# Stage schedule of the two-layer pipelined transformer kernel: placement of the second layer's q/k strip copy across turns

A Trainium2 kernel in raw Bass, reviewed for correctness before it was run.

## The reference

~~~python
import numpy as np
import jax
import jax.numpy as jnp
def _softmax(x, axis=-1):
    return jax.nn.softmax(x, axis=axis)
def _gelu(x):
    return jax.nn.gelu(x, approximate=True)
def _silu(x):
    return jax.nn.silu(x)
def _sigmoid(x):
    return jax.nn.sigmoid(x)
def _layernorm(x, axis=-1, eps=1e-05):
    m = jnp.mean(x, axis=axis, keepdims=True)
    v = jnp.var(x, axis=axis, keepdims=True)
    return (x - m) / jnp.sqrt(v + eps)
def _scatter_add(tgt, idx, src, axis=0):
    return tgt.at[idx].add(src)
def _segment_sum(src, seg, n):
    return jax.ops.segment_sum(src, seg, n)
kernel_name = 'mk_prb_d2_jaxref_r8_fe89d1'
def setup_inputs(seed: int=0):
    np.random.seed(seed)
    _w = jnp.asarray
    def _L0_attn_setup():
        import jax, jax.numpy as jnp
        import numpy as np
        import math
        B, S, HID, H = (2, 256, 128, 16)
        D = HID // H
        def _get_slopes(n):
            start = 2 ** (-2 ** (-(math.log2(n) - 3)))
            return np.array([start * 2 ** (-i) for i in range(n)], dtype=np.float32)
        key = jax.random.key(seed)
        ks = jax.random.split(key, 9)
        sc = 1.0 / math.sqrt(HID)
        return {'x': jax.random.normal(ks[0], (B, S, HID), dtype=jnp.float32), 'Wq': jax.random.normal(ks[1], (HID, HID), dtype=jnp.float32) * sc, 'bq': jnp.zeros((HID,), dtype=jnp.float32), 'Wk': jax.random.normal(ks[2], (HID, HID), dtype=jnp.float32) * sc, 'bk': jnp.zeros((HID,), dtype=jnp.float32), 'Wv': jax.random.normal(ks[3], (HID, HID), dtype=jnp.float32) * sc, 'bv': jnp.zeros((HID,), dtype=jnp.float32), 'Wo': jax.random.normal(ks[4], (HID, HID), dtype=jnp.float32) * sc, 'bo': jnp.zeros((HID,), dtype=jnp.float32), 'slopes': jnp.asarray(_get_slopes(H))}
    _L0_attn_in = _L0_attn_setup()
    def _L0_ffn_setup():
        import jax, jax.numpy as jnp
        import numpy as np
        TOP_K = 2
        def _swiglu_mlp(x, wgu, wd, inter):
            gu = x @ wgu
            a = jax.nn.silu(gu[:, :inter]) * gu[:, inter:]
            return a @ wd
        key = jax.random.key(seed)
        ks = jax.random.split(key, 6)
        H, I, E = (128, 352, 8)
        B, S = (2, 128)
        w = 0.02
        return {'x': jax.random.normal(ks[0], (B, S, H), jnp.float32), 'gate_w': jax.random.normal(ks[1], (H, E), jnp.float32) * w, 'base_wgu': jax.random.normal(ks[2], (H, 2 * I), jnp.float32) * w, 'base_wd': jax.random.normal(ks[3], (I, H), jnp.float32) * w, 'exp_wgu': jax.random.normal(ks[4], (E, H, 2 * I), jnp.float32) * w, 'exp_wd': jax.random.normal(ks[5], (E, I, H), jnp.float32) * w}
    _L0_ffn_in = _L0_ffn_setup()
    def _L1_attn_setup():
        import jax, jax.numpy as jnp
        import numpy as np
        import math
        NUM_HEADS = 16
        def _alibi_bias(L, num_heads):
            slopes = jnp.power(2.0, jnp.linspace(-4.0, -0.3, num_heads))
            pos = jnp.arange(L, dtype=jnp.float32)
            return -(slopes[:, None] * pos[None, :])
        key = jax.random.key(seed)
        ks = jax.random.split(key, 9)
        B, L, D = (2, 256, 128)
        s = 0.02
        return {'x': jax.random.normal(ks[0], (B, L, D), dtype=jnp.float32), 'Wq': jax.random.normal(ks[1], (D, D), dtype=jnp.float32) * s, 'bq': jax.random.normal(ks[2], (D,), dtype=jnp.float32) * s, 'Wk': jax.random.normal(ks[3], (D, D), dtype=jnp.float32) * s, 'bk': jax.random.normal(ks[4], (D,), dtype=jnp.float32) * s, 'Wv': jax.random.normal(ks[5], (D, D), dtype=jnp.float32) * s, 'bv': jax.random.normal(ks[6], (D,), dtype=jnp.float32) * s, 'Wo': jax.random.normal(ks[7], (D, D), dtype=jnp.float32) * s, 'bo': jax.random.normal(ks[8], (D,), dtype=jnp.float32) * s}
    _L1_attn_in = _L1_attn_setup()
    def _L1_ffn_setup():
        import jax, jax.numpy as jnp
        import numpy as np
        B, S, K, N = (8, 1024, 128, 128)
        key = jax.random.key(seed)
        k1, k2, k3, k4 = jax.random.split(key, 4)
        x = jax.random.normal(k1, (B, S, K), dtype=jnp.float32)
        CB = jnp.clip(jnp.round(jax.random.normal(k2, (N, K), dtype=jnp.float32) * 42.0), -127.0, 127.0)
        SCB = jax.random.uniform(k3, (N,), dtype=jnp.float32, minval=0.5, maxval=2.0)
        bias = jax.random.normal(k4, (N,), dtype=jnp.float32) * 0.02
        return {'x': x, 'CB': CB, 'SCB': SCB, 'bias': bias}
    _L1_ffn_in = _L1_ffn_setup()
    _d = {'L0_attn_x': _L0_attn_in['x'], 'L0_attn_Wq': _L0_attn_in['Wq'], 'L0_attn_bq': _L0_attn_in['bq'], 'L0_attn_Wk': _L0_attn_in['Wk'], 'L0_attn_bk': _L0_attn_in['bk'], 'L0_attn_Wv': _L0_attn_in['Wv'], 'L0_attn_bv': _L0_attn_in['bv'], 'L0_attn_Wo': _L0_attn_in['Wo'], 'L0_attn_bo': _L0_attn_in['bo'], 'L0_attn_slopes': _L0_attn_in['slopes'], 'L0_ffn_gate_w': _L0_ffn_in['gate_w'], 'L0_ffn_base_wgu': _L0_ffn_in['base_wgu'], 'L0_ffn_base_wd': _L0_ffn_in['base_wd'], 'L0_ffn_exp_wgu': _L0_ffn_in['exp_wgu'], 'L0_ffn_exp_wd': _L0_ffn_in['exp_wd'], 'L1_attn_Wq': _L1_attn_in['Wq'], 'L1_attn_bq': _L1_attn_in['bq'], 'L1_attn_Wk': _L1_attn_in['Wk'], 'L1_attn_bk': _L1_attn_in['bk'], 'L1_attn_Wv': _L1_attn_in['Wv'], 'L1_attn_bv': _L1_attn_in['bv'], 'L1_attn_Wo': _L1_attn_in['Wo'], 'L1_attn_bo': _L1_attn_in['bo'], 'L1_ffn_CB': _L1_ffn_in['CB'], 'L1_ffn_SCB': _L1_ffn_in['SCB'], 'L1_ffn_bias': _L1_ffn_in['bias']}
    _x0 = _d['L0_attn_x']
    _d['L0_attn_x'] = jax.random.normal(jax.random.fold_in(jax.random.key(seed), 1), (32, 256, 128), dtype=_x0.dtype)
    del _x0
    return _d
def reference(L0_attn_x, L0_attn_Wq, L0_attn_bq, L0_attn_Wk, L0_attn_bk, L0_attn_Wv, L0_attn_bv, L0_attn_Wo, L0_attn_bo, L0_attn_slopes, L0_ffn_gate_w, L0_ffn_base_wgu, L0_ffn_base_wd, L0_ffn_exp_wgu, L0_ffn_exp_wd, L1_attn_Wq, L1_attn_bq, L1_attn_Wk, L1_attn_bk, L1_attn_Wv, L1_attn_bv, L1_attn_Wo, L1_attn_bo, L1_ffn_CB, L1_ffn_SCB, L1_ffn_bias):
    def _L0_attn_ref(x, Wq, bq, Wk, bk, Wv, bv, Wo, bo, slopes):
        import jax, jax.numpy as jnp
        import numpy as np
        import math
        B, S, HID, H = (2, 256, 128, 16)
        D = HID // H
        def _get_slopes(n):
            start = 2 ** (-2 ** (-(math.log2(n) - 3)))
            return np.array([start * 2 ** (-i) for i in range(n)], dtype=np.float32)
        b, s, hid = x.shape
        h = slopes.shape[0]
        d = hid // h
        q = (x @ Wq.T + bq).reshape(b, s, h, d).transpose(0, 2, 1, 3)
        k = (x @ Wk.T + bk).reshape(b, s, h, d).transpose(0, 2, 1, 3)
        v = (x @ Wv.T + bv).reshape(b, s, h, d).transpose(0, 2, 1, 3)
        scores = jnp.einsum('bhqd,bhkd->bhqk', q, k) / jnp.sqrt(jnp.float32(d))
        pos = jnp.arange(s)
        dist = (pos[None, :] - pos[:, None]).astype(x.dtype)
        scores = scores + slopes[None, :, None, None] * dist[None, None]
        attn = jax.nn.softmax(scores, axis=-1)
        ctx = jnp.einsum('bhqk,bhkd->bhqd', attn, v)
        ctx = ctx.transpose(0, 2, 1, 3).reshape(b, s, hid)
        return ctx @ Wo.T + bo
    def _L0_ffn_ref(x, gate_w, base_wgu, base_wd, exp_wgu, exp_wd):
        import jax, jax.numpy as jnp
        import numpy as np
        TOP_K = 2
        def _swiglu_mlp(x, wgu, wd, inter):
            gu = x @ wgu
            a = jax.nn.silu(gu[:, :inter]) * gu[:, inter:]
            return a @ wd
        orig_shape = x.shape
        H = orig_shape[-1]
        I = base_wd.shape[0]
        E = gate_w.shape[1]
        xt = x.reshape(-1, H)
        T = xt.shape[0]
        base_y = _swiglu_mlp(xt, base_wgu, base_wd, I)
        logits = xt @ gate_w
        probs = jax.nn.softmax(logits.astype(jnp.float32), axis=-1)
        topw, topi = jax.lax.top_k(probs, TOP_K)
        topw = topw / jnp.sum(topw, axis=-1, keepdims=True)
        topw = topw.astype(x.dtype)
        cw = jnp.zeros((T, E), x.dtype).at[jnp.arange(T)[:, None], topi].add(topw)
        out = base_y
        for e in range(E):
            ye = _swiglu_mlp(xt, exp_wgu[e], exp_wd[e], I)
            out = out + cw[:, e:e + 1] * ye
        return out.reshape(orig_shape)
    def _L1_attn_ref(x, Wq, bq, Wk, bk, Wv, bv, Wo, bo):
        import jax, jax.numpy as jnp
        import numpy as np
        import math
        NUM_HEADS = 16
        def _alibi_bias(L, num_heads):
            slopes = jnp.power(2.0, jnp.linspace(-4.0, -0.3, num_heads))
            pos = jnp.arange(L, dtype=jnp.float32)
            return -(slopes[:, None] * pos[None, :])
        B, L, D = x.shape
        H = NUM_HEADS
        hd = D // H
        scale = math.sqrt(hd)
        def proj(W, b):
            return (jnp.einsum('bld,ed->ble', x, W) + b).reshape(B, L, H, hd)
        q = proj(Wq, bq)
        k = proj(Wk, bk)
        v = proj(Wv, bv)
        scores = jnp.einsum('bqhd,bkhd->bhqk', q, k) / scale
        bias = _alibi_bias(L, H)
        scores = scores + bias[None, :, None, :]
        attn = jax.nn.softmax(scores, axis=-1)
        out = jnp.einsum('bhqk,bkhd->bqhd', attn, v).reshape(B, L, D)
        return jnp.einsum('bld,ed->ble', out, Wo) + bo
    def _L1_ffn_ref(x, CB, SCB, bias):
        import jax, jax.numpy as jnp
        import numpy as np
        B, S, K, N = (8, 1024, 128, 128)
        out = jnp.einsum('bsk,nk->bsn', x, CB)
        out = out * (SCB * (1.0 / 127.0)) + bias
        return out
    x = L0_attn_x
    xn = _layernorm(x, axis=-1)
    x = x + _L0_attn_ref(xn, L0_attn_Wq, L0_attn_bq, L0_attn_Wk, L0_attn_bk, L0_attn_Wv, L0_attn_bv, L0_attn_Wo, L0_attn_bo, L0_attn_slopes) + _L0_ffn_ref(xn, L0_ffn_gate_w, L0_ffn_base_wgu, L0_ffn_base_wd, L0_ffn_exp_wgu, L0_ffn_exp_wd)
    xn = _layernorm(x, axis=-1)
    x = x + _L1_attn_ref(xn, L1_attn_Wq, L1_attn_bq, L1_attn_Wk, L1_attn_bk, L1_attn_Wv, L1_attn_bv, L1_attn_Wo, L1_attn_bo) + _L1_ffn_ref(xn, L1_ffn_CB, L1_ffn_SCB, L1_ffn_bias)
    return x
_drawn_inputs = setup_inputs
def setup_inputs(seed=0):
    import zlib
    import numpy as np
    out = dict(_drawn_inputs(seed))
    spreads = {'L0_attn_bq': (0.0, 2.0),
     'L0_attn_bk': (0.0, 2.0),
     'L0_attn_bv': (0.0, 0.45),
     'L0_attn_bo': (0.0, 0.399)}
    factors = {'L0_ffn_gate_w': 8.0,
     'L0_ffn_base_wgu': 6.1,
     'L0_ffn_base_wd': 6.134,
     'L0_ffn_exp_wgu': 8.0,
     'L0_ffn_exp_wd': 8.0,
     'L1_attn_Wq': 8.0,
     'L1_attn_bq': 8.0,
     'L1_attn_Wk': 8.0,
     'L1_attn_bk': 64.0,
     'L1_attn_Wv': 8.0,
     'L1_attn_bv': 8.0,
     'L1_attn_Wo': 8.0,
     'L1_attn_bo': 22.135,
     'L1_ffn_bias': 22.637}
    for name, (base, spread) in spreads.items():
        noise = np.random.default_rng([zlib.crc32(name.encode()), seed]).standard_normal(out[name].shape)
        drawn = base * np.exp(spread * noise) if base else spread * noise
        out[name] = jnp.asarray(drawn.astype(out[name].dtype))
    for name, factor in factors.items():
        out[name] = (out[name] * factor).astype(out[name].dtype)
    return out
~~~

## The kernel before

This version passed the check below.

Parts that the change does not touch are left out, as marked.

~~~python
import numpy as np
from contextlib import ExitStack
import concourse.bass as bass
from concourse import mybir
BATCHES, SEQ, HID = 32, 256, 128
HEADS = 16
HEAD_DIM = HID // HEADS
INTER = 352
EXPERTS = 8
MLPS = EXPERTS + 1
QT = SEQ // 128
FT = -(-INTER // 128)
F_ROWS = [min(128, INTER - 128 * f) for f in range(FT)]
UNITS = MLPS * FT
TURNS = BATCHES
EPS = 1e-5
DEPTH = 3
X_SCALE = 16.0
W_SCALE = 64.0
A_SCALE = 16.0
QK_SCALE = 32.0
SIGMA = QK_SCALE * QK_SCALE
GU_SCALE = X_SCALE * W_SCALE
Y_SCALE = A_SCALE * W_SCALE
STRIP = 64
PARTS = 8
MAX_ROW = PARTS * (HEAD_DIM - 1) + 3
HANDOVER = 15
def unit_of(w):
    u = (w - HANDOVER) % UNITS
    return u // FT, u % FT
ATTENTION = {
    0: ([], [("pv", 1, 3)], [("norm", 0, 0)]),
    1: ([("norm_ctx", 1, 3)], [], []),
    2: ([("max", 1, 0)], [("ctxT", 1, 0)], [("xn", 0, 0), ("exp", 0, 0)]),
    3: ([("max", 1, 1)], [("out", 1, 0)], [("exp", 0, 1)]),
    4: ([], [("pv", 0, 0)], [("hold", 1, 0), ("xT", 0, 0)]),
    5: ([("max", 1, 2)], [("exp", 0, 2)], [("norm_ctx", 0, 0)]),
    6: ([("max", 1, 3)], [("exp", 0, 3)], [("qk", 0, 0)]),
    7: ([], [("pv", 0, 1)], [("split_qk", 0, 0), ("v", 1, 0)]),
    8: ([("max", 1, 4)], [("exp", 0, 4)], [("norm_ctx", 0, 1), ("strips", 0, 0)]),
    9: ([("max", 1, 5)], [("exp", 0, 5)], [("router", 0, 0)]),
    10: ([], [("pv", 0, 2)], [("e2", 0, 0), ("split_x", 0, 0)]),
    11: ([("max", 1, 6)], [("exp", 0, 6)], [("norm_ctx", 0, 2), ("cw", 0, 0)]),
    12: ([("max", 1, 7)], [("exp", 0, 7)], []),
    13: ([("maxT", 1, 0)], [("pv", 0, 3)], [("strips2", 0, 0)]),
    14: ([("norm_ctx", 0, 3)], [], []),
    15: ([("max", 0, 0)], [("ctxT", 0, 0)], [("exp", 1, 0)]),
    16: ([("max", 0, 1)], [("exp", 1, 1)], [("v", 0, 0), ("keep_x", 0, 0)]),
    17: ([], [("pv", 1, 0)], []),
    18: ([("max", 0, 2)], [("exp", 1, 2)], [("norm_ctx", 1, 0)]),
    19: ([("max", 0, 3)], [("out", 0, 0)], [("exp", 1, 3), ("start", 0, 0), ("load", 0, 0), ("norm", 1, 0)]),
    20: ([], [("pv", 1, 1)], [("xn", 1, 0)]),
    21: ([("max", 0, 4)], [("exp", 1, 4)], [("norm_ctx", 1, 1), ("xT", 1, 0)]),
    22: ([("max", 0, 5)], [("exp", 1, 5)], [("qk", 1, 0)]),
    23: ([], [("pv", 1, 2)], [("split_qk", 1, 0)]),
    24: ([("max", 0, 6)], [("exp", 1, 6)], [("norm_ctx", 1, 2), ("strips", 1, 0)]),
    25: ([("max", 0, 7)], [("exp", 1, 7)], [("dense", 1, 0)]),
    26: ([("strips2", 1, 0)], [], [("maxT", 0, 0)]),
}
def order_of_stages():
    s = []
    for w in range(UNITS):
        before = [(w - k) % UNITS for k in range(4)]
        early, middle, late = ATTENTION[w]
        if unit_of(before[3])[1] == FT - 1:
            s.append(("y_read", 0, before[3]))
        up, gate = ("up", 0, w), ("gate_u", 0, before[1])
        s += [up, gate] if w else [gate, up]
        s += [("tanh", 0, w)] + early + [("gate_g", 0, w), ("high", 0, before[1]), ("low", 0, before[1])]
        s += middle + [("down", 0, before[2])] + late
    return s
STAGES = order_of_stages()
PIPE = ("up", "high", "tanh", "gate_g", "gate_u", "low", "down", "y_read")
def ahead_of_turns():
    keep, window = [], 0
    for s in STAGES:
        kind, l, n = s
        if kind in ("up",):
            window = n
        if kind in PIPE:
            u = (n - HANDOVER) % UNITS
            if n >= HANDOVER and window >= HANDOVER:
                keep.append(s)
        elif kind == "max" and l == 0:
            keep.append(s)
        elif l == 0 and kind in ("maxT", "norm", "xn", "xT", "qk", "split_qk", "router", "e2", "cw", "strips", "strips2", "v", "start", "load", "split_x", "keep_x"):
            keep.append(s)
    return keep
TAIL = [("pv", 1, 3), ("norm_ctx", 1, 3), ("ctxT", 1, 0), ("out", 1, 0)]
FIRST = ahead_of_turns()
LAST = [s for s in STAGES if s[1] == 1 and s[0] in ("max", "exp", "pv", "norm_ctx", "ctxT", "out", "hold", "v", "maxT")]
END = TAIL
PROGRAMS = {"first": FIRST, "turn": STAGES, "last": LAST, "end": END}
MISC = ("xT", "qk", "v", "router", "maxT", "pv", "norm_ctx", "ctxT", "out", "dense")
RANK = {name: {s: n for n, s in enumerate(p)} for name, p in PROGRAMS.items()}
LINKS = {"norm": 2, "router": 3, "cw": 5, "norm_ctx": 1, "split_x": 1}
class Signal:
    def __init__(self, sem, signals):
        self.sem, self.signals = sem, signals
        self.done, total = {}, {}
        for name, program in PROGRAMS.items():
            count, self.done[name] = 0, {}
            for s in program:
                count += signals(s)
                self.done[name][s] = count
            total[name] = count
        self.per = total["turn"]
        self.prime = self.per - total["first"]
        after_loop = self.per * (TURNS + 1)
        self.base = {"first": self.prime, "last": after_loop, "end": after_loop + total["last"]}
        self.total = after_loop + total["last"] + total["end"]
    def before(self, turn, here):
        return self.at(turn, here, here, self.signals(here))
    def at(self, turn, here, stage, short=0):
        name = turn if isinstance(turn, str) else "turn"
        rank = RANK[name]
        this = stage in rank and rank[stage] <= rank[here]
        if isinstance(turn, str):
            return self.base[name] + (self.done[name][stage] - short if this else 0)
        return (turn + (1 if this else 0)) * self.per + (self.done[name][stage] - short)
def of(*kinds, layer=None, number=1):
    return lambda s: number if s[0] in kinds and layer in (None, s[1]) else 0
def build(nc, x, w_gu, w_down, w_sq, cb, gate, b_col, b_row, slopes, parts, k_rows, ident_in, iota_in, out):
    f32, f16, u32 = mybir.dt.float32, mybir.dt.float16, mybir.dt.uint32
    ALU, ACT, AX = mybir.AluOpType, mybir.ActivationFunctionType, mybir.AxisListType
    with ExitStack() as ctx:
        def sb(name, shape, dt=f32):
            return ctx.enter_context(nc.sbuf_tensor(name, shape, dt))
        def sem(name):
            return ctx.enter_context(nc.semaphore(name))
        wgu32 = sb("wgu32", [128, MLPS * 2 * INTER])
        wd32 = sb("wd32", [128, MLPS * FT * 128])
        wgu = sb("wgu", [128, 2, MLPS, 2, INTER], f16)
        wd = sb("wd", [128, 2, MLPS, FT, 128], f16)
        wsq = sb("wsq", [128, 8, 128])
        cbs = sb("cbs", [128, 128])
        gates = sb("gates", [128, EXPERTS])
        bcol = sb("bcol", [128, 6])
        bcols = sb("bcols", [128, 4])
        brow = sb("brow", [128, 4, QT, 128])
        bv_cols = sb("bv_cols", [128, 2, 128])
        ident = sb("ident", [128, 128])
        iota = sb("iota", [128, EXPERTS])
        slope32, slope_rest = sb("slope32", [128, 2, HEADS // 2]), sb("slope_rest", [128, 2, HEADS // 2])
        slope_part, slope_row = sb("slope_part", [128, 3, 2, HEADS // 2], f16), sb("slope_row", [128, 2, HEADS // 2])
        part_mask = sb("part_mask", [128, 3])
        x_in = sb("x_in", [128, QT, HID])
        acc = sb("acc", [128, QT, HID])
        x_mid = sb("x_mid", [128, QT, HID])
        res1 = sb("res1", [128, QT, HID])
        res_hold = sb("res_hold", [128, QT, HID])
        y_out = sb("y_out", [128, QT, HID])
        x16 = [sb("x16_late", [128, 2, SEQ], f16), sb("x16_early", [128, 2, SEQ], f16)]
        both = lambda name, shape, dt=f32: [sb(f"{name}{l}", shape, dt) for l in (0, 1)]
        stats, mv, rstd = both("stats", [128, QT, 6]), both("mv", [128, QT, 2]), both("rstd", [128, QT])
        var = both("var", [128, QT])
        minus_half = sb("minus_half", [128, QT])
        xn, xs = both("xn", [128, QT, HID]), both("xs", [128, SEQ])
        qk32, qk16 = both("qk32", [128, 2, SEQ]), both("qk16", [128, 2, 2, SEQ], f16)
        strips1, strips2 = both("strips1_", [128, 2, HEADS // 2, SEQ], f16), both("strips2_", [128, 2, HEADS // 2, SEQ], f16)
        V = both("V", [128, QT, HEADS, 32])
        row_max, max_t = both("row_max", [128, QT, HEADS]), both("max_t", [HEADS, SEQ], f16)
        ctx_n, ctx_t = both("ctx_n", [128, QT, HID]), both("ctx_t", [128, SEQ])
        prob = sb("prob", [128, 2, QT, 2, 2, SEQ])
        pv_sb = sb("pv_sb", [128, 2, SEQ])
        rden = sb("rden", [128, QT, 4])
        tanh_sb, gated = sb("tanh_sb", [128, FT, SEQ]), sb("gated", [128, FT, SEQ])
        a32 = sb("a32", [128, DEPTH, SEQ])
        a16 = sb("a16", [128, DEPTH, 2, SEQ], f16)
        y_sb = sb("y_sb", [128, QT, HID])
        logit = sb("logit", [128, QT, EXPERTS])
        top = sb("top", [128, QT, 8])
        topi = sb("topi", [128, QT, 8], u32)
        topf = sb("topf", [128, QT, 2])
        gap, e2, den = sb("gap", [128, QT]), sb("e2", [128, QT]), sb("den", [128, QT])
        w12 = sb("w12", [128, QT, 2])
        pick = sb("pick", [128, 2, QT, EXPERTS])
        cw = sb("cw", [128, QT, EXPERTS])
        ps_max = ctx.enter_context(nc.psum_tensor("ps_max", [128, 2, 2, SEQ], f32))
        ps_exp = ctx.enter_context(nc.psum_tensor("ps_exp", [128, 2, 2, SEQ], f32))
        ps_gu = [ctx.enter_context(nc.psum_tensor(f"ps_gu{n}", [128, 2, SEQ], f32)) for n in (0, 1)]
        ps_y = ctx.enter_context(nc.psum_tensor("ps_y", [128, 512], f32))
        ps_misc = ctx.enter_context(nc.psum_tensor("ps_misc", [128, 512], f32))
        scratch = [nc.dram_tensor(f"scratch{l}", [2, 2, 128, SEQ], f16, kind="Internal").ap() for l in (0, 1)]
        consts_in, weights_in, x_first = sem("consts_in"), sem("weights_in"), sem("x_first")
        cleared, rows_in = sem("cleared"), sem("rows_in")
        bv_spread, bv_out, biases_ready, weights_split = sem("bv_spread"), sem("bv_out"), sem("biases_ready"), sem("weights_split")
        by_stage = []
        def signal(name, *kinds, layer=None, number=1):
            by_stage.append(Signal(sem(name), of(*kinds, layer=layer, number=number)))
            return by_stage[-1]
        misc_full = signal("misc_full", *MISC)
        misc_out = signal("misc_out", *MISC)
        max_full = signal("max_full", "max", number=2)
        max_used = signal("max_used", "max", number=2)
        exp_full = signal("exp_full", "exp")
        exp_used = signal("exp_used", "exp")
        gu_full = signal("gu_full", "up")
        tanh_done = signal("tanh_done", "tanh")
        gated_done = signal("gated_done", "gate_g")
        a_done = signal("a_done", "gate_u")
        hi_done = signal("hi_done", "high")
        lo_done = signal("lo_done", "low")
        y_full = Signal(sem("y_full"), lambda s: int(s[0] == "down" and unit_of(s[2])[1] == FT - 1))
        by_stage.append(y_full)
        y_read = signal("y_read", "y_read")
        y_added = signal("y_added", "y_read")
        acc_set = signal("acc_set", "start")
        cw_set = signal("cw_set", "start")
        x_loaded = signal("x_loaded", "load", number=16)
        var_done = signal("var_done", "norm")
        rstd_done = signal("rstd_done", "norm")
        res_set = signal("res_set", "norm", layer=1)
        held = signal("held", "hold")
        normed = signal("normed", "xn")
        x_split = signal("x_split", "split_x")
        x_kept = signal("x_kept", "keep_x")
        qk_high = signal("qk_high", "split_qk")
        qk_low = signal("qk_low", "split_qk")
        qk_written = signal("qk_written", "split_qk", number=16)
        qk_read = [signal(f"qk_read{l}", "strips", layer=l, number=96) for l in (0, 1)]
        copied = [signal(f"copied{l}", "strips2", layer=l, number=16) for l in (0, 1)]
        max_read = [signal(f"max_read{l}", "maxT", layer=l, number=32) for l in (0, 1)]
        gap_ready = signal("gap_ready", "router")
        e2_ready = signal("e2_ready", "e2")
        stored = signal("stored", "out", layer=1, number=16)
        dve_link = Signal(sem("dve_link"), lambda s: LINKS.get(s[0], 0))
        by_stage.append(dve_link)
        CONSTS = 16 * 9
        def run(engine, stage):
            for s in FIRST:
                stage(*s, "first")
            for g in by_stage:
                engine.wait_ge(g.sem, g.per)
            with engine.Fori(0, TURNS) as i:
                for s in STAGES:
                    stage(*s, i)
            for g in by_stage:
                engine.wait_ge(g.sem, g.base["last"])
            for s in LAST:
                stage(*s, "last")
            for g in by_stage:
                engine.wait_ge(g.sem, g.base["end"])
            for s in END:
                stage(*s, "end")
        block = ctx.enter_context(nc.Block())
        @block.sync
        def _(sp):
            for g in by_stage:
                if g.prime:
                    sp.sem_inc(g.sem, g.prime)
            for dst, src in ((wsq[:, :, :], w_sq), (gates[:, :], gate), (bcol[:, :], b_col), (ident[:, :], ident_in),
                             (iota[:, :], iota_in), (brow[:, :, :, :], b_row), (cbs[:, :], cb), (slope32[:, :, :], slopes),
                             (part_mask[:, :], parts)):
                sp.dma_start(dst, src).then_inc(consts_in, 16)
            sp.dma_start(x_in[:, :, :], x[0]).then_inc(x_first, 16)
            sp.dma_start(wgu32[:, :], w_gu).then_inc(weights_in, 16)
            sp.dma_start(wd32[:, :], w_down).then_inc(weights_in, 16)
            for l in (0, 1):
                for strips in (strips1[l], strips2[l]):
                    sp.dma_start(strips[:, 1, :, :], k_rows).then_inc(rows_in, 16)
            def number(value):
# ... lines 264 to 270 left out
            def stage(kind, l, n, turn):
# ... lines 272 to 279 left out
                elif kind == "strips":
                    through = number(max_full.at(turn, here, ("max", l, 7)))
                    written, kept = number(qk_written.at(turn, here, ("split_qk", l, 0))), number(copied[l].at(turn, here, ("strips2", l, 0)))
                    sp.wait_ge(max_full.sem, through)
                    sp.wait_ge(copied[l].sem, kept)
                    sp.wait_ge(qk_written.sem, written)
                    for side, halves in ((0, (0, 0, 1)), (1, (0, 1, 0))):
                        for r, half in enumerate(halves):
                            sp.dma_start(strips1[l][r:128:PARTS, side, :, :],
                                         scratch[l][half, side].rearrange("(g p) t -> p g t", p=16)).then_inc(qk_read[l].sem, 16)
                elif kind == "strips2":
                    through, there = number(exp_full.at(turn, here, ("exp", l, 7))), number(qk_read[l].at(turn, here, ("strips", l, 0)))
                    sp.wait_ge(exp_full.sem, through)
                    sp.wait_ge(qk_read[l].sem, there)
                    sp.dma_start(strips2[l][:, :, :, :], strips1[l][:, :, :, :]).then_inc(copied[l].sem, 16)
                elif kind == "maxT":
                    there, copy = number(misc_out.at(turn, here, here)), number(copied[l].at(turn, here, ("strips2", l, 0)))
                    sp.wait_ge(misc_out.sem, there)
                    sp.wait_ge(copied[l].sem, copy)
                    for j in (0, 1):
                        row = STRIP * j + MAX_ROW
                        sp.dma_start(strips2[l][row:row + 1, 0, :, :], max_t[l][j:HEADS:2, :]).then_inc(max_read[l].sem, 16)
                elif kind == "out" and l == 1:
                    wait_first(misc_out, turn, here, here)
# ... lines 304 to 342 left out
        def _(act):
            act.wait_ge(biases_ready, 1)
            def stage(kind, l, n, turn):
# ... lines 346 to 365 left out
                elif kind == "exp":
                    act.wait_ge(exp_full.sem, exp_full.at(turn, here, here))
                    nc.scalar.activation(prob[:, n // 2 % 2, n % 2], ps_exp[:, :, :, :], ACT.Exp,
                                         scale=1.0 / SIGMA).then_inc(exp_used.sem, 1)
                elif kind in ("xT", "qk", "v", "maxT", "pv", "ctxT"):
                    act.wait_ge(misc_full.sem, misc_full.at(turn, here, here))
                    if kind == "xT":
# ... lines 373 to 378 left out
                    elif kind == "v":
                        last = nc.scalar.activation(V[l][:, :, :, 0:HEAD_DIM],
                                                    ps_misc[:, 0:QT * HID].rearrange("p (t h d) -> p t h d", t=QT, d=HEAD_DIM),
                                                    ACT.Copy, scale=1.0 / X_SCALE)
                    elif kind == "maxT":
                        last = nc.scalar.activation(max_t[l][:, :], ps_misc[0:HEADS, 0:SEQ], ACT.Copy, scale=-1.0 / SIGMA)
                    elif kind == "pv":
# ... lines 386 to 394 left out
        def _(dve):
            def number(value):
                return value if isinstance(value, int) else dve.to_reg(value)
            def stage(kind, l, n, turn):
# ... lines 399 to 476 left out
                elif kind == "cw":
# ... lines 478 to 486 left out
                    link(nc.vector.tensor_tensor(pick[:, 0], pick[:, 0], pick[:, 1], ALU.add))
                elif kind == "norm_ctx":
                    dve.wait_ge(misc_full.sem, misc_full.at(turn, here, here))
                    src = ps_misc[:, 0:SEQ].rearrange("p (t c m) -> p t c m", t=QT, c=4)
# ... lines 491 to 528 left out
            for l in (0, 1):
                for strips in (strips1[l], strips2[l]):
                    nc.vector.tensor_copy(strips[:, 0, :, :], slope_row[:, l, :].unsqueeze(2).to_broadcast([128, HEADS // 2, SEQ]))
            for l in (0, 1):
# ... lines 533 to 561 left out
        def _(pe):
            def stage(kind, l, n, turn):
# ... lines 564 to 592 left out
                elif kind in ("max", "exp"):
# ... lines 594 to 597 left out
                    else:
                        full, used, bank, src, one, other, rows = exp_full, exp_used, ps_exp, strips2[l], 1, 0, MAX_ROW + 1
                        if n == 0:
                            pe.wait_ge(max_read[l].sem, max_read[l].at(turn, here, ("maxT", l, 0)))
                    a, t = n // 2, n % 2
                    for j in (0, 1):
# ... lines 604 to 611 left out
                elif kind in MISC:
# ... lines 613 to 625 left out
                    elif kind == "router":
                        for t in range(QT):
                            last = nc.tensor.matmul(ps_misc[:, EXPERTS * t:EXPERTS * (t + 1)], xs[l][:, 128 * t:128 * t + 128], gates[:, :],
                                                    start=True, stop=True)
                    elif kind == "maxT":
                        pe.wait_ge(max_used.sem, max_used.at(turn, here, ("max", l, 7)))
                        for t in range(QT):
                            last = nc.tensor.transpose(ps_misc[0:HEADS, 128 * t:128 * t + 128], row_max[l][:, t, :], ident[:, :])
                    elif kind == "pv":
                        pe.wait_ge(exp_used.sem, exp_used.at(turn, here, ("exp", l, 2 * n + 1)))
                        for t in range(QT):
                            for c in range(4):
                                last = nc.tensor.matmul(ps_misc[32 * c:32 * c + 32, 0:SEQ], V[l][:, t, 4 * n + c, :],
                                                        prob[:, n % 2, t, c % 2, c // 2, :], start=(t == 0), stop=(t == QT - 1))
                    elif kind == "norm_ctx":
                        for t in range(QT):
                            last = nc.tensor.transpose(ps_misc[:, 128 * t:128 * t + 128], pv_sb[:, n % 2, 128 * t:128 * t + 128], ident[:, :])
# ... lines 643 to 659 left out
def kernel(**inputs):
# ... lines 661 to 690 left out
    aps = [nc.dram_tensor(k, v.shape, mybir.dt.from_np(v.dtype), kind="ExternalInput").ap() for k, v in arrays.items()]
    out = nc.dram_tensor("out", (TURNS + 2, 128, QT, HID), mybir.dt.float32, kind="ExternalOutput").ap()
# ... lines 693 to 696 left out
~~~

## The change

The kernel runs attention for two layers as a software pipeline over 27 windows per turn, with the second layer of a sequence spilling into the following turns. The change moves the DMA that copies the second layer's q/k strips from `strips1` to `strips2` out of the last window and into window 1 of the next turn. The copy still comes before the row-max transpose in window 13 and the exp matmuls from window 15 on. It no longer has to wait in window 26 for that turn's exp matmuls and freshly written strips. The wait values follow automatically, because `Signal.at` derives them from the rank of each stage.

~~~diff
--- before.py
+++ after.py
@@ -30,9 +30,9 @@
     u = (w - HANDOVER) % UNITS
     return u // FT, u % FT
 ATTENTION = {
     0: ([], [("pv", 1, 3)], [("norm", 0, 0)]),
-    1: ([("norm_ctx", 1, 3)], [], []),
+    1: ([("norm_ctx", 1, 3)], [], [("strips2", 1, 0)]),
     2: ([("max", 1, 0)], [("ctxT", 1, 0)], [("xn", 0, 0), ("exp", 0, 0)]),
     3: ([("max", 1, 1)], [("out", 1, 0)], [("exp", 0, 1)]),
     4: ([], [("pv", 0, 0)], [("hold", 1, 0), ("xT", 0, 0)]),
     5: ([("max", 1, 2)], [("exp", 0, 2)], [("norm_ctx", 0, 0)]),
@@ -55,9 +55,9 @@
     22: ([("max", 0, 5)], [("exp", 1, 5)], [("qk", 1, 0)]),
     23: ([], [("pv", 1, 2)], [("split_qk", 1, 0)]),
     24: ([("max", 0, 6)], [("exp", 1, 6)], [("norm_ctx", 1, 2), ("strips", 1, 0)]),
     25: ([("max", 0, 7)], [("exp", 1, 7)], [("dense", 1, 0)]),
-    26: ([("strips2", 1, 0)], [], [("maxT", 0, 0)]),
+    26: ([], [], [("maxT", 0, 0)]),
 }
 def order_of_stages():
     s = []
     for w in range(UNITS):
~~~

## The check

The check is the build for the chip, then a run in the instruction-level simulator with its race detector on. The run must end, and the outputs must be finite and agree with the reference within bounds. The ways it can end:

A. it passes
B. a data race: two accesses to the same memory (SBUF, PSUM or DRAM) that nothing orders, a PSUM bank conflict among them
C. a semaphore race: a wait that different increments can meet, or an increment or clear that is not ordered with a wait and can change what the wait sees
D. deadlock or hang: instructions wait on each other for ever, whether the build finds the cycle, the simulator stops, or the run times out
E. NaN or inf turns up in an output or on the way
F. wrong values: finite, but they differ from the reference by more than the check allows
G. a read of memory that was never written or still holds another tile's data, or an access out of bounds
H. the build refuses the kernel: no space, an operand or instruction that the hardware rules do not allow, or a check of the builder such as low-precision accumulation
I. the chip stops the program with an error

## The review, before the run

The moved stage reads `strips1[1]`, writes `strips2[1]` and increments `copied[1]` by 16. The sequence that ran layer 0 in turn i has its layer-1 strips written in window 24 of turn i. Its layer-1 max runs in windows 2 to 12 of turn i+1, maxT in 13 and exp in 15 to 25.

**Copy against its source.** `qk_read[l].at(turn, here, ("strips", l, 0))` now finds strips ranked after the copy. It therefore asks for turn*96+96, which is the previous turn's six DMAs. On turn 0 the prime of 96 meets it. The bytes then read were set at start-up: side 0 from `slope_row` and side 1 from `k_rows`, over all 128 partitions. SP reaches this point only after every signal of FIRST, which includes PE and DVE work behind the preamble. No unwritten read.

**Copy against readers of `strips2[1]`.** `exp_full.at(turn, here, ("exp", l, 7))` gives the previous turn's last exp, the last PE reader. The earlier max-row DMA is ordered through `max_read`, PE and `exp_full`. Safe.

**Next overwrite of `strips1[1]`.** Strips in window 24 waits `copied[l]` at (turn+1)*16+16, hence 32 on turn 0. That is the prime of 16 plus this turn's copy. Layer-1 max in windows 2 to 12 reads `strips1[1]` beside the copy, which is read against read, and strips still waits `max_full`. Safe.

**maxT in window 13.** It waits for this turn's copy before writing the max row, and PE waits `max_read` before exp 0. Safe.

**Semaphore totals.** `copied[1]` has 16 per turn, none in FIRST or LAST, and a prime of 16. After 32 turns it holds 528. `base["last"]` is 16*33 = 528. Every drain wait is met, and no wait asks for a copy that is not issued. No deadlock.

**Max row in LAST.** maxT there no longer follows a copy that waited for exp in turn 31. The wait on all signals at `base["last"]` includes `exp_full`, so the write is still ordered after those reads.

**The drain after the loop.** This place deserves the least trust. The copy used to run in the same turn as strips. Turn 31 thus left sequence 31 in both strip buffers, and the drain needed no copy. Now the copy for sequence i runs in turn i+1. The loop is `Fori(0, TURNS)` with TURNS = 32, so the copy for sequence 31 belongs to a turn 32 that does not exist.

The drain program is `LAST = [s for s in STAGES if s[1] == 1 and s[0] in ("max", "exp", "pv", "norm_ctx", "ctxT", "out", "hold", "v", "maxT")]`. It has no `strips2`.

Traced out: window 1 of turn 31 copies sequence 30. Window 24 of turn 31 puts sequence 31 into `strips1[1]`. In LAST, max reads `strips1[1]` and gets sequence 31's row maxima. maxT writes them into row 59 (and 64+59) of `strips2[1]`. Exp then multiplies `strips2[1]`, which still holds sequence 30's q and k. LAST and END apply those probabilities to sequence 31's V, and END stores the result as the last output sequence.

No wait objects, because `copied.at("last", ...)` falls back to `base["last"]`, which is already met.

**Size of the error.** The wrong row maximum cancels in the normalisation, but the wrong scores do not. Layer-1 q has a spread near 1.8 and k near 2.2, so scores spread by about 4 and the softmax is far from uniform. The attention term is of order one or more beside an FFN term near 4.7. One sequence of 32 carries a gross error.

A row's largest score minus the foreign maximum stays within a few tens, so fp32 exp neither overflows nor empties a row. The output is finite. Sequences 0 to 30 get the right strips.

**Build.** Shapes, dtypes and allocations are unchanged.

Chances: A 3%, B 3%, C 1%, D 2%, E 1%, F 88%, G 1%, H 0.5%, I 0.5%.

Forecast: F

## The result

The version gave wrong values.

~~~text
output 0 (32, 256, 128): relative error 6.217e-02 (under 2e-2 is asked for); farthest at (31, 188, 19): -5.672529220581055 for 7.51986837387085
~~~

## The repair

A later version passed the same check. Against the failing version:

~~~diff
--- before.py
+++ after.py
@@ -83,19 +83,19 @@
             if n >= HANDOVER and window >= HANDOVER:
                 keep.append(s)
         elif kind == "max" and l == 0:
             keep.append(s)
         elif l == 0 and kind in ("maxT", "norm", "xn", "xT", "qk", "split_qk", "router", "e2", "cw", "strips", "strips2", "v", "start", "load", "split_x", "keep_x"):
             keep.append(s)
     return keep
 TAIL = [("pv", 1, 3), ("norm_ctx", 1, 3), ("ctxT", 1, 0), ("out", 1, 0)]
 FIRST = ahead_of_turns()
-LAST = [s for s in STAGES if s[1] == 1 and s[0] in ("max", "exp", "pv", "norm_ctx", "ctxT", "out", "hold", "v", "maxT")]
+LAST = [s for s in STAGES if s[1] == 1 and s[0] in ("max", "exp", "pv", "norm_ctx", "ctxT", "out", "hold", "v", "maxT", "strips2")]
 END = TAIL
 PROGRAMS = {"first": FIRST, "turn": STAGES, "last": LAST, "end": END}
 MISC = ("xT", "qk", "v", "router", "maxT", "pv", "norm_ctx", "ctxT", "out", "dense")
 RANK = {name: {s: n for n, s in enumerate(p)} for name, p in PROGRAMS.items()}
 LINKS = {"norm": 2, "router": 3, "cw": 5, "norm_ctx": 1, "split_x": 1}
 class Signal:
     def __init__(self, sem, signals):
         self.sem, self.signals = sem, signals
         self.done, total = {}, {}
~~~

## Why

The change moves a layer-1 stage across the turn boundary, but the list that drains the pipeline keeps its old contents.

Sequence i gets its layer-1 strips from `("strips", 1, 0)` in window 24 of turn i. The max matmuls in windows 2 to 12 and the exp matmuls in windows 15 to 25 of turn i+1 use them. Before the change, `("strips2", 1, 0)` stood in window 26, after the strips stage of the same turn. Turn 31 therefore left sequence 31 in both `strips1[1]` and `strips2[1]`, and the drain needed no copy.

With the stage in window 1, the copy for sequence i runs in turn i+1. The loop is `engine.Fori(0, TURNS)` with 32 turns, so its copies carry the start-up contents in turn 0 and then sequences 0 to 30 in turns 1 to 31. The copy for sequence 31 belongs to the drain program. The filter that builds `LAST` names `"max"`, `"exp"`, `"pv"`, `"norm_ctx"`, `"ctxT"`, `"out"`, `"hold"`, `"v"` and `"maxT"`, but not `"strips2"`.

In `LAST` the following happens:
- max reads `strips1[1]`, which holds sequence 31;
- maxT writes sequence 31's row maxima into partitions 59 and 123 of `strips2[1]`;
- exp multiplies `strips2[1]`, whose q and k are still sequence 30's;
- pv applies these probabilities to sequence 31's V, in stages 0 to 2 here and in stage 3 in `END`.

Layer-1 attention of the last sequence is thus wrong and finite. The tool's farthest element, at (31, 188, 19), lies in that sequence. If the relative error is a root-sum-square ratio over 32 sequences of equal norm, 6.217e-02 would mean about 0.35 on sequence 31 alone. The formula of the measure is not shown.

No wait objects, because the counts close without the missing copy. `copied[1]` has 16 per turn and a prime of 16. After the loop it stands at 16 + 32*16 = 528, which is `base["last"]`. In the failing version `copied[l].at("last", ...)` finds no such stage in the rank of `LAST` and returns that same 528. The stale read is fully ordered, so the race detector has nothing to report.

The repair is one word: `"strips2"` is added to the kinds in `LAST`. The condition `s[1] == 1` admits only the layer-1 stage. In the order of `STAGES` it falls after `("norm_ctx", 1, 3)` and before `("max", 1, 0)`. Every signal is recounted from `PROGRAMS`:
- the copy waits for `exp_full` at its base, so the loop's exp matmuls have finished reading `strips2[1]`;
- it waits for `qk_read[1]` at 96*33 = 3168, so sequence 31's strips have landed;
- maxT now waits for `copied[1]` at 528 + 16 = 544 before it writes the max rows.

This is a cure. The missing work is issued and ordered, and the new position in window 1 stays. The diff has no other line, and the repaired version passed. Moving the stage back also works, since the version before the change passed.

No per-sequence error is printed, so that sequences 0 to 30 were right in the failing run follows from the code, not from the message.

## On a chip

The fault would give the same kind of wrong last sequence on a chip, because the copy is never issued and no timing can supply it. This rests on the code; no run on a chip is shown.

## The review in hindsight

The review was right in cause, place and letter. The deciding step was to follow one sequence across the end of the loop: "the copy for sequence 31 belongs to a turn 32 that does not exist", and then to find no `strips2` in the filter of `LAST`. It also explained why nothing would hang or race, by counting `copied[1]` to 528 and noting that the wait in the drain falls back to the base. The reported element in sequence 31 agrees with its trace.

One closing was thinner than the rest. For the copy in turn 0 it said that SP arrives after "every signal of FIRST, which includes PE and DVE work behind the preamble". That names no wait for the `k_rows` DMAs or for the slope fill; the preamble waits lie mostly in the lines left out. The repaired version still runs that early copy and passed, so the conclusion held.

## What to carry to other kernels

When a stage of a software pipeline moves across the boundary of the loop body, follow the first and the last item through it and check that the prologue and drain programs gained or lost the stage accordingly. Balanced semaphore totals do not show that the work is complete: here wait values were derived from the same stage lists, so a stage missing from the drain also vanished from what the drain waits for. An error that peaks in the last item of a batch is a reason to read the drain list first.
